# A change to a kernel

A Trainium2 kernel in raw Bass. Each change is traced through the code before it is run; then its result is given, and at the end why.

## The inputs

From the reference program:

~~~python
kernel_name = 'mk_lm_tower_d1_tok_ids1024_r4_347945'
~~~

The reference program's inputs, by name, type and shape:

~~~text
x: int32 [64, 256]
L0_tok_embed_table: float32 [32768, 256]
L0_attn_Wf: float32 [256, 256]
L0_attn_Wi: float32 [256, 256]
L0_attn_Wh: float32 [256, 256]
L0_ffn_fast_b: float32 [16, 16]
L0_ffn_w_fc: float32 [1024, 256]
L0_ffn_w_proj: float32 [256, 1024]
L0_ffn_u: float32 [1024, 16]
L0_ffn_v: float32 [16, 256]
L0_ffn_gate: float32 []
~~~

## The kernel

This version passes the check below. Parts that the changes do not touch are left out, as marked.

~~~python
from contextlib import ExitStack
import concourse.bass as bass
from concourse import mybir
ALU = mybir.AluOpType
ACT = mybir.ActivationFunctionType
AX = mybir.AxisListType.X
F32 = mybir.dt.float32
F16 = mybir.dt.float16
BF16 = mybir.dt.bfloat16
I32 = mybir.dt.int32
P = 128
SEQS, T = 64, 256
D = 256
V = 32768
HID = 1024
R = 16
CHUNK = 512
N = SEQS * T // CHUNK
TILES = CHUNK // P
KD = D // P
FC = HID // P
EPS = 1e-5
FMAX = 3.4028234663852886e38
EXPONENT = 0x7F800000
W_TOP = 2.0 ** 10
LOW_TOP = 2.0 ** 10
RELU_TOP = 2.0 ** 6
BLOCK = 32
B = P // BLOCK
FIRST_LOOP, LAST_LOOP = 5, N - 4
def build(nc, spill, ids, table, wf, wi, wh, fast_b, w_fc, w_proj, u, v, gate, out):
    ctx = ExitStack()
    with ctx:
        def sb(name, shape, dt=F32):
            return ctx.enter_context(nc.sbuf_tensor(name, shape, dt))
        def sem(name):
            return ctx.enter_context(nc.semaphore(name))
# ... lines 38 to 62 left out
        x_cols = [sb(f"x_cols{k}", [P, 2 - k, 2, TILES, KD, P], F16) for k in range(2)]
        forget = sb("forget", [P, KD, CHUNK])
        inp = sb("inp", [P, KD, CHUNK])
        cand_sig = sb("cand_sig", [P, KD, CHUNK])
        cand_lin = sb("cand_lin", [P, KD, CHUNK])
        cand = sb("cand", [P, KD, CHUNK])
        value = sb("value", [P, KD, CHUNK])
        hid = sb("hid", [P, KD, CHUNK])
        hid_blocks = sb("hid_blocks", [P, CHUNK])
        hid_rows = sb("hid_rows", [P, TILES, P])
        low = sb("low", [P, CHUNK], F16)
        relu = sb("relu", [P, FC // 2, 2, CHUNK])
# ... lines 75 to 124 left out
        turned = ctx.enter_context(nc.psum_tensor("turned", [P, 1024], F32))
        y_ps = ctx.enter_context(nc.psum_tensor("y_ps", [P, TILES, D], F32))
        bank = [ctx.enter_context(nc.psum_tensor(f"bank{k}", [P, CHUNK], F32)) for k in range(4)]
# ... lines 128 to 143 left out
        fc_ready, fc_turned, fc_copied, pj_ready, pj_turned, pj_copied, pj_spread = (sem(x) for x in (
            "fc_ready", "fc_turned", "fc_copied", "pj_ready", "pj_turned", "pj_copied", "pj_spread"))
        pool_passed, dve_passed, sp_passed = sem("pool_passed"), sem("dve_passed"), sem("sp_passed")
        raw_cleared = sem("raw_cleared")
        idx_set = sem("idx_set")
# ... lines 149 to 160 left out
        gate_done = sem("gate_done")
        gate_taken = sem("gate_taken")
        cand_ready = sem("cand_ready")
        value_ready = sem("value_ready")
        scanned = sem("scanned")
        hid_turned = sem("hid_turned")
        blocks_ready = sem("blocks_ready")
        blocks_spilled = sem("blocks_spilled")
        blocks_moved = [sem("blocks_moved_even"), sem("blocks_moved_odd")]
        h1_low = sem("h1_low")
        h1_ready = sem("h1_ready")
        low_done = sem("low_done")
        low_hi_ready = sem("low_hi_ready")
        low_ready = sem("low_ready")
        fc_done = sem("fc_done")
        relu_ready = sem("relu_ready")
        sq_ready = sem("sq_ready")
        sq_hi_ready = sem("sq_hi_ready")
        sq_lo_ready = sem("sq_lo_ready")
        y_done = sem("y_done")
        y_scaled = sem("y_scaled")
        out_ready = sem("out_ready")
        stored = [sem("stored_even"), sem("stored_odd")]
        def wait(eng, s, count):
            if not isinstance(count, int) or count > 0:
                eng.wait_ge(s, count)
        def pass_on(eng, passed, n):
            if not isinstance(n, int):
                eng.sem_inc(passed, 1)
        def steps(eng, step):
            for n in range(FIRST_LOOP):
                step(n, n // 2, n % 2)
            with eng.Fori(0, (LAST_LOOP + 1 - FIRST_LOOP) // 2) as i:
                step(i * 2 + FIRST_LOOP, i + FIRST_LOOP // 2, FIRST_LOOP % 2)
                step(i * 2 + FIRST_LOOP + 1, i + (FIRST_LOOP + 1) // 2, (FIRST_LOOP + 1) % 2)
            for n in range(LAST_LOOP + 1, N + 1):
                step(n, n // 2, n % 2)
        def known_below(n, limit):
            return not isinstance(n, int) or n < limit
        def x_part(k, par, part):
            return x_cols[k][:, par, part, :, :, :]
        block = ctx.enter_context(nc.Block())
        @block.sync
        def _(sp):
            sp.dma_start(ids_sb[:, :], ids.rearrange("b (h p) -> (b h) p", p=P)).then_inc(ids_in, 16)
            for g, w in enumerate((wf, wi, wh)):
                sp.dma_start(w_raw[:, 2 * g:2 * g + 2, :], w.rearrange("(h p) d -> p h d", p=P)).then_inc(w_in, 16)
            sp.dma_start(v_sb[:, :], v[:, :]).then_inc(low_in, 16)
            sp.dma_start(fb_sb[:, :], fast_b[:, :]).then_inc(low_in, 16)
            sp.dma_start(gate_sb[:, :], gate.partition_broadcast(P)).then_inc(low_in, 16)
            sp.dma_start(u_raw[:, :, :], u.rearrange("(g p) r -> p g r", p=P)).then_inc(low_in, 16)
            sp.dma_start(fc_raw[:, :, :], w_fc.rearrange("(g p) d -> p g d", p=P)).then_inc(fc_in, 16)
            sp.dma_start(pj_raw[:, :, :], w_proj.rearrange("(g p) f -> p g f", p=P)).then_inc(pj_in, 16)
            def turn_rows(k, c, par):
                for part, ready in enumerate((x_hi_ready[k], x_lo_ready[k])):
                    sp.wait_ge(ready, c + 1)
                    pass_on(sp, sp_passed, c)
                    sp.dma_start_transpose(x_part(k, par, part).rearrange("p j k t -> p (j k) t"),
                                           x_rows[k][:, part, :, :].rearrange("p j d -> p (j d)"))\
                        .then_inc(x_landed[k], 16)
            turn_rows(0, 0, 0)
            def store(c, par):
                first = sp.snap(c * CHUNK) if not isinstance(c, int) else c * CHUNK
                sp.wait_ge(out_ready, c + 1)
                sp.dma_start(out[bass.ds(first, CHUNK), :].rearrange("(j p) d -> p j d", p=P),
                             out_sb[:, par, :, :]).then_inc(stored[par], 16)
            def spill_blocks(c):
                sp.wait_ge(blocks_ready, c + 1)
                pass_on(sp, sp_passed, c)
                sp.dma_start(spill[:, :], hid_blocks[:, :]).then_inc(blocks_spilled, 16)
            def fetch_rows(c, par):
                sp.wait_ge(blocks_spilled, 16 * (c + 1))
                wait(sp, h1_low, c)
                pass_on(sp, sp_passed, c)
                rows = spill.rearrange("(i t) (j q c) -> i t j q c", t=BLOCK, j=TILES, q=B)
                for i in range(B):
                    sp.dma_start(hid_rows[:, :, BLOCK * i:BLOCK * (i + 1)],
                                 rows[i].rearrange("t j q c -> q t j c")).then_inc(blocks_moved[par], 16)
            def step(n, h, par):
                if not isinstance(n, int) or n > 0:
                    wait(sp, fc_done, FC * (n - 1))
                    pass_on(sp, sp_passed, n)
                    turn_rows(1, n - 1, 0)
                if known_below(n, N):
                    spill_blocks(n)
                    fetch_rows(n, par)
                if known_below(n, N - 1):
                    wait(sp, gate_done, 6 * n)
                    pass_on(sp, sp_passed, n)
                    turn_rows(0, n + 1, 1 - par)
                if not isinstance(n, int) or n > 1:
                    store(n - 2, par)
            steps(sp, step)
            store(N - 1, (N - 1) % 2)
            for s in stored:
                sp.wait_ge(s, 16 * (N // 2))
        @block.gpsimd
        def _(pool):
            pool.memset(ident[:, :], 0.0).then_inc(blank_ready, 1)
            pool.memset(minus_half[:, :], -0.5).then_inc(consts_ready, 1)
            pool.memset(plus_half[:, :], 0.5).then_inc(consts_ready, 1)
            pool.memset(ones[:, :], 1.0).then_inc(consts_ready, 1)
            pool.wait_ge(blank_ready, 1)
            pool.affine_select(out=ident[:, :], in_=ident[:, :], compare_op=ALU.not_equal, fill=1.0, base=0,
                               pattern=[[-1, P]], channel_multiplier=1).then_inc(ident_ready, 1)
            def clear(c, par):
                wait(pool, h0_ready, c - 1)
                pass_on(pool, pool_passed, c)
                pool.memset(rows_raw[:, par, :, :], 0.0).then_inc(raw_cleared, 1)
            def fetch_index(c, par):
                pool.tensor_copy(idx_now[:, par, :], idx_all[:, bass.ds(c * TILES, TILES)]).then_inc(idx_set, 1)
                pool.wait_ge(raw_cleared, c + 1)
                pool.wait_ge(idx_set, c + 1)
                pass_on(pool, pool_passed, c)
            def gather(c, par):
                for j in range(TILES):
                    pool.indirect_dma_start(
                        rows_raw[:, par, j, :], None, table,
                        bass.IndirectOffsetOnAxis(ap=idx_now[:, par, j:j + 1], axis=0),
                        bounds_check=V - 1, oob_is_err=False).then_inc(gathered[par], 16)
            def root(k, c):
                pool.wait_ge(moments_ready[k], TILES * (c + 1))
                wait(pool, normed_ready[k], TILES * c)
                pass_on(pool, pool_passed, c)
                pool.tensor_scalar(var_eps[k][:, :], moments[k][:, :, 1], EPS, None, ALU.add)\
                    .then_inc(var_ready[k], 1)
                pool.tensor_scalar(minus_mean[k][:, :], moments[k][:, :, 0], -1.0, None, ALU.mult)\
                    .then_inc(var_ready[k], 1)
                pool.wait_ge(var_ready[k], 2 * c + 2)
                pool.tensor_tensor(rstd[k][:, :], var_eps[k][:, :], minus_half[:, :], ALU.pow)\
                    .then_inc(rstd_set[k], 1)
                pool.wait_ge(rstd_set[k], c + 1)
                pool.tensor_tensor(shift[k][:, :], minus_mean[k][:, :], rstd[k][:, :], ALU.mult)\
                    .then_inc(rstd_ready[k], 1)
            clear(0, 0)
            clear(1, 1)
            pool.wait_ge(idx_ready, 1)
            for c in range(3):
                if c == 2:
                    root(0, 0)
                    clear(2, 0)
                fetch_index(c, c % 2)
                gather(c, c % 2)
            def step(n, h, par):
                start = isinstance(n, int) and n == 0
                first = isinstance(n, int) and n == 1
                if not start and not first:
                    root(1, n - 1)
                if known_below(n, N - 1) and not first:
                    root(0, n + 1)
                if known_below(n, N - 3):
                    clear(n + 3, 1 - par)
                    fetch_index(n + 3, 1 - par)
                    gather(n + 3, 1 - par)
                if start:
                    pool.wait_ge(a_summed, 1)
                    pool.tensor_tensor(a_norm[:, :], a_ss[:, :], plus_half[:, :], ALU.pow).then_inc(a_rooted, 1)
                    root(1, 0)
                    pool.wait_ge(u_scaled, 1)
                    pool.tensor_tensor(u_diag[:, :, :], ident[:, :].unsqueeze(1).to_broadcast([P, FC, P]),
                                       u_inv[:, :].unsqueeze(2).to_broadcast([P, FC, P]), ALU.mult)\
                        .then_inc(diag_ready, 1)
                if first:
                    root(0, 2)
            steps(pool, step)
        @block.scalar
        def _(act):
            act.wait_ge(fc_in, 16)
            for g in range(FC):
                act.activation(fc_a[:, g, :], fc_raw[:, g, :], ACT.Abs, accum_out=fc_s[:, 0, g:g + 1])\
                    .then_inc(abs_summed, 1)
            for b in range(3):
                act.wait_ge(w_turned, b + 1)
                act.activation(w_hi[:, :, :, :].rearrange("p k g e -> p (k g e)")[:, b * 512:(b + 1) * 512],
                               bank[b][:, :], ACT.Copy).then_inc(w_hi_ready, 1)
            act.wait_ge(pj_in, 16)
            for k in range(KD):
                act.activation(pj_a[:, k, :], pj_raw[:, k, :], ACT.Abs, accum_out=pj_s[:, 0, k:k + 1])\
                    .then_inc(abs_summed, 1)
            def normalise(k, c, rows):
                act.wait_ge(rstd_ready[k], c + 1)
                wait(act, x_hi_ready[k], c)
                wait(act, x_lo_ready[k], c)
                for j in range(TILES):
                    act.activation(normed[k][:, j, :], rows[:, j, :], ACT.Identity, bias=shift[k][:, j:j + 1],
                                   scale=rstd[k][:, j:j + 1]).then_inc(normed_ready[k], 1)
            def x_high(k, c):
                act.wait_ge(normed_ready[k], TILES * (c + 1))
                wait(act, x_landed[k], 32 * c)
                act.activation(x_rows[k][:, 0, :, :], normed[k][:, :, :], ACT.Copy).then_inc(x_hi_ready[k], 1)
            normalise(0, 0, h0[:, 0, :, :])
            x_high(0, 0)
            def low_high(m):
                act.wait_ge(low_done, m + 1)
                wait(act, fc_done, FC * m)
                act.activation(low[:, :], bank[0][:, :], ACT.Copy).then_inc(low_hi_ready, 1)
            def copy_fc(b):
                k, g = divmod(4 * b, FC)
                act.wait_ge(fc_turned, b + 1)
                act.activation(fc_t[:, k, g * P:(g + 4) * P], fc_area[b], ACT.Copy).then_inc(fc_copied, 1)
            def copy_proj(b):
                act.wait_ge(pj_turned, b + 1)
                act.activation(proj_t[:, 2 * b:2 * b + 2, :], y_ps[:, 2 * (b % 2):2 * (b % 2) + 2, :], ACT.Copy)\
                    .then_inc(pj_copied, 1)
            def evict(n, e, q, dst, func, bias=0.0):
                g = min(q, 2)
                act.wait_ge(gate_done, 6 * n + 3 * e + g + 1)
                if q == 0:
                    wait(act, scanned, 4 * (n - 1) + 2 * e + 2)
                if q == 1:
                    wait(act, value_ready, 2 * (n - 1) + e + 1)
                if q >= 2:
                    wait(act, cand_ready, 2 * (n - 1) + e + 1)
                act.activation(dst[:, e, :], bank[gate_bank[3 * e + g]][:, :], func, bias=bias,
                               scale=w_back[:, 2 * g + e:2 * g + e + 1]).then_inc(gate_taken, 1)
            def clip(m, f):
                p = f // 2
                act.wait_ge(fc_done, FC * m + f + 1)
                wait(act, sq_ready, 4 * (m - 1) + p + 1)
                wait(act, sq_hi_ready, 4 * (m - 1) + p + 1)
                act.activation(relu[:, p, f % 2, :], bank[fc_bank[f]][:, :], ACT.Relu,
                               scale=relu_scale[:, f:f + 1]).then_inc(relu_ready, 1)
            def square_high(m, p):
                act.wait_ge(relu_ready, FC * m + 2 * p + 2)
                wait(act, y_done, m)
                act.activation(sq_hi[:, 2 * p:2 * p + 2, :], relu[:, p, :, :], ACT.Square).then_inc(sq_hi_ready, 1)
            def square(m, p):
                act.wait_ge(relu_ready, FC * m + 2 * p + 2)
                wait(act, sq_lo_ready, 4 * (m - 1) + p + 1)
                act.activation(sq[:, p, :, :], relu[:, p, :, :], ACT.Square).then_inc(sq_ready, 1)
            def step(n, h, par):
                m = n - 1
                front = known_below(n, N)
                back = not isinstance(n, int) or n > 0
                start = isinstance(n, int) and n == 0
                first = isinstance(n, int) and n == 1
                late = back and not first
                if late:
                    normalise(1, m, h1[:, 1 - par, :, :])
                    x_high(1, m)
                if front:
                    evict(n, 0, 0, forget, ACT.Sigmoid)
                    if start:
                        act.wait_ge(fb_turned, 1)
                        act.activation(fb_t[:, :], y_ps[0:R, 2, 32:32 + R], ACT.Copy).then_inc(fb_ready, 1)
                    evict(n, 0, 1, inp, ACT.Sigmoid)
                    if start:
                        act.wait_ge(a_ready, 1)
                        act.activation(a_sb[:, :], y_ps[0:R, 1, :], ACT.Copy).then_inc(a_copied, 1)
                        act.activation(a_sq[:, :], y_ps[0:R, 1, :], ACT.Square, accum_out=a_ss[:, :])\
                            .then_inc(a_summed, 1)
                    evict(n, 0, 2, cand_sig, ACT.Sigmoid)
                    evict(n, 0, 3, cand_lin, ACT.Identity, 0.5)
                    if known_below(n, N - 1) and not first:
                        normalise(0, n + 1, h0[:, 1 - par, :, :])
                        x_high(0, n + 1)
                    evict(n, 1, 0, forget, ACT.Sigmoid)
                    evict(n, 1, 1, inp, ACT.Sigmoid)
                if back:
                    low_high(m)
                if first:
                    for b in range(2):
                        copy_fc(b)
                if front:
                    evict(n, 1, 2, cand_sig, ACT.Sigmoid)
                    evict(n, 1, 3, cand_lin, ACT.Identity, 0.5)
                if first:
                    for b in range(2, 4):
                        copy_fc(b)
                    for b in range(2):
                        act.wait_ge(u_turned, b + 1)
                        act.activation(low_u[:, b * 512:(b + 1) * 512], y_half[b], ACT.Copy)\
                            .then_inc(u_copied, 1)
                if back:
                    clip(m, 0)
                    clip(m, 1)
                    square_high(m, 0)
                    square(m, 0)
                    if first:
                        copy_proj(0)
                    clip(m, 2)
                    clip(m, 3)
                    if first:
                        copy_proj(1)
                        normalise(0, n + 1, h0[:, 1 - par, :, :])
                        x_high(0, n + 1)
                    clip(m, 4)
                    square_high(m, 1)
                    clip(m, 5)
                    square(m, 1)
                    if first:
                        copy_proj(2)
                    clip(m, 6)
                    clip(m, 7)
                    square_high(m, 2)
                    square(m, 2)
                    if first:
                        copy_proj(3)
                    square_high(m, 3)
                    square(m, 3)
                if start:
                    normalise(1, 0, h1[:, 0, :, :])
                    x_high(1, 0)
            steps(act, step)
        @block.tensor
        def _(pe):
            pe.wait_ge(ident_ready, 1)
            pe.wait_ge(ids_masked, 1)
            pe.transpose(y_ps[:, 0, 0:P], ids_f[:, 3, :], ident[:, :]).then_inc(ids_turned, 1)
# ... lines 470 to 473 left out
                    ins = pe.transpose(bank[b][:, q * P:(q + 1) * P], w_raw[:, g, k * P:(k + 1) * P], ident[:, :])
                ins.then_inc(w_turned, 1)
            def low_rank_product(p):
                if p == 0:
                    pe.wait_ge(low_in, 64)
                    pe.transpose(y_ps[0:R, 2, 32:32 + R], fb_sb[:, :], ident[0:R, 0:R]).then_inc(fb_turned, 1)
                if p == 1:
                    pe.wait_ge(fb_ready, 1)
                    pe.matmul(y_ps[0:R, 1, :], fb_t[:, :], v_sb[:, :], start=True, stop=True).then_inc(a_ready, 1)
                if p == 5:
                    pe.wait_ge(a_scaled, 2)
                    for k in range(KD):
                        pe.transpose(y_ps[:, 2, 64 + k * R:64 + (k + 1) * R], a_sb[:, k * P:(k + 1) * P],
                                     ident[0:R, 0:R]).then_inc(a_turned, 1)
                    pe.matmul(y_ps[:, 2, 0:R], a_nb[:, :], ident[0:R, 0:R], start=True, stop=True)\
                        .then_inc(anorm_spread, 1)
            def turn_bound():
                pe.wait_ge(bound_set, 1)
                pe.transpose(y_ps[:, 2, P:D], bound_b[:, :], ident[:, :]).then_inc(bound_spread, 1)
            def spread_proj_scale():
                pe.wait_ge(scales_set, KD)
                for k in range(KD):
                    ins = pe.matmul(y_ps[:, 3, k * P:(k + 1) * P], pj_b[:, k, :], ident[:, :], start=True, stop=True)
                ins.then_inc(pj_spread, 1)
            def turn_fc(b):
                if b >= 2:
                    pe.wait_ge(fc_copied, b - 1)
                for q in range(4):
                    k, g = divmod(4 * b + q, FC)
                    ins = pe.matmul(fc_area[b][:, q * P:(q + 1) * P], fc_b[:, g, k * P:(k + 1) * P], u_diag[:, g, :],
                                    start=True, stop=True)
                ins.then_inc(fc_turned, 1)
            def turn_u():
                for b in range(2):
                    pe.wait_ge(u_ready, b + 1)
                    for q in range(4):
                        ins = pe.transpose(y_half[b][:, q * P:(q + 1) * P],
                                           u_parts[:, 4 * b + q, :, :, :, :].rearrange("p a b c r -> p (a b c r)"),
                                           ident[:, :])
                    ins.then_inc(u_turned, 1)
            def turn_proj(b):
                pe.wait_ge(pj_ready, KD)
                if b < 2:
                    pe.wait_ge(u_copied, 2)
                else:
                    pe.wait_ge(pj_copied, b - 1)
                for f in range(2):
                    for k in range(KD):
                        ins = pe.transpose(y_ps[:, 2 * (b % 2) + f, k * P:(k + 1) * P],
                                           pj_raw[:, k, (2 * b + f) * P:(2 * b + f + 1) * P], ident[:, :])
                ins.then_inc(pj_turned, 1)
            def low_rank(n, m, front):
                pe.wait_ge(x_landed[1], 32 * (m + 1))
                if isinstance(n, int) and n == 1:
                    pe.wait_ge(low_a_ready, 1)
                if front:
                    pe.wait_ge(gate_taken, 8 * n + 1)
                else:
                    pe.wait_ge(relu_ready, FC * (n - 2) + 6)
                for k in range(KD):
                    for part in range(2):
                        ins = pe.matmul(bank[0][:, :], low_a[:, k, :], x_part(1, 0, part)[:, :, k, :],
                                        start=(k == 0 and part == 0), stop=(k == KD - 1 and part == 1))
                ins.then_inc(low_done, 1)
            def project(c):
                wait(pe, y_scaled, c)
                if isinstance(c, int) and c == 0:
                    pe.wait_ge(pj_copied, 4)
                for f in range(FC):
                    if f % 2 == 0:
                        pe.wait_ge(sq_hi_ready, 4 * c + f // 2 + 1)
                        pe.wait_ge(sq_lo_ready, 4 * c + f // 2 + 1)
                    for j in range(TILES):
                        for part in (sq_hi, sq_lo):
                            ins = pe.matmul(y_ps[:, j, :], part[:, f, j * P:(j + 1) * P], proj_t[:, f, :],
                                            start=(f == 0 and j % 2 == 0 and part is sq_hi),
                                            stop=(f == FC - 1 and part is sq_lo), skip_group_check=True)
                ins.then_inc(y_done, 1)
            def step(n, h, par):
                m = n - 1
                front = known_below(n, N)
                back = not isinstance(n, int) or n > 0
                if front:
                    pe.wait_ge(x_landed[0], 32 * (n + 1))
                    for p in range(6):
                        e, g = divmod(p, 3)
                        if p < 4:
                            wait(pe, relu_ready, FC * (n - 2) + (6, 7, 8, 5)[p])
                            if isinstance(n, int) and n == 1:
                                pe.wait_ge(gate_taken, 8)
                            if isinstance(n, int) and n == 0:
                                pe.wait_ge(w_lo_ready, 3)
                        else:
                            pe.wait_ge(gate_taken, 8 * n + (2, 4)[p - 4])
                        q = 2 * g + e
                        for k in range(KD):
                            for w in (w_hi, w_lo):
                                for part in range(2):
                                    ins = pe.matmul(bank[gate_bank[p]][:, :], w[:, k, q, :],
                                                    x_part(0, par, part)[:, :, k, :],
                                                    start=(k == 0 and w is w_hi and part == 0),
                                                    stop=(k == KD - 1 and w is w_lo and part == 1))
                        ins.then_inc(gate_done, 1)
                        if p == 2 and (not isinstance(n, int) or n > 1):
                            project(n - 2)
                        if back and p == 4:
                            low_rank(n, m, True)
                        if isinstance(n, int) and n == 0:
                            low_rank_product(p)
                        if isinstance(n, int) and (n, p) == (1, 4):
                            pe.wait_ge(h1_ready, 1)
                            pe.wait_ge(fc_ready, FC)
                            pe.wait_ge(diag_ready, 1)
                            for b in range(2):
                                turn_fc(b)
                elif back:
                    project(n - 2)
                    low_rank(n, m, False)
                if isinstance(n, int) and n == 1:
                    turn_bound()
                    spread_proj_scale()
                    for b in range(2, 4):
                        turn_fc(b)
                    turn_u()
                    pe.wait_ge(fc_copied, 4)
                    pe.wait_ge(u_copied, 2)
                    pe.wait_ge(u_ready, 2)
                for f in range(FC):
                    if back:
                        if f == 1:
                            pe.wait_ge(low_ready, m + 1)
                            pe.wait_ge(low_hi_ready, m + 1)
                        elif f > 3:
                            pe.wait_ge(relu_ready, FC * m + f - 3)
                        elif front:
                            pe.wait_ge(gate_taken, 8 * n + (5, 0, 6, 8)[f])
                        else:
                            pe.wait_ge(relu_ready, FC * (n - 2) + (5, 0, 7, 8)[f])
                        dst = bank[fc_bank[f]]
                        for k in range(KD):
                            for part in range(2):
                                pe.matmul(dst[:, :], fc_t[:, k, f * P:(f + 1) * P], x_part(1, 0, part)[:, :, k, :],
                                          start=(k == 0 and part == 0), stop=False)
                        if f == 0:
                            pe.wait_ge(low_ready, m + 1)
                        pe.matmul(dst[:, :], low_u[:, f * P:(f + 1) * P], low[:, :], start=False, stop=True)\
                            .then_inc(fc_done, 1)
                    if isinstance(n, int) and n == 1 and f in (1, 2, 4, 5):
                        turn_proj((1, 2, 4, 5).index(f))
                    if front and f == 4:
                        pe.wait_ge(scanned, 4 * (n + 1))
                        wait(pe, h1_ready, n)
                        for j in range(TILES):
                            ins = pe.transpose(turned_rows[:, j, P:D], hid[:, 1, j * P:(j + 1) * P], ident[:, :])
# ... lines 628 to 631 left out
        def _(dve):
            chain = [0]
            def mark(ins):
                chain[0] += 1
                return ins.then_inc(dve_chain, 1)
            def settle():
                dve.wait_ge(dve_chain, chain[0])
# ... lines 639 to 669 left out
            def guard(c, wait_h, par):
                dve.wait_ge(gathered[par], wait_h)
                wait(dve, h0_ready, c)
                dve.tensor_scalar(rows_fin[:, :, :], rows_raw[:, par, :, :], -FMAX, FMAX, ALU.max, ALU.min)\
                    .then_inc(raw_bounded, 1)
            def guard_sum(c, par):
                dve.wait_ge(raw_bounded, c + 1)
                dve.scalar_tensor_tensor(h0[:, par, :, :], rows_raw[:, par, :, :], 0.0, rows_fin[:, :, :],
                                         ALU.min, ALU.max).then_inc(h0_ready, 1)
            def measure(k, c, rows):
                for j in range(TILES):
                    dve.bn_stats(stats[k][:, j, :], rows[:, j, :]).then_inc(stats_ready[k], 1)
                dve.wait_ge(stats_ready[k], TILES * (c + 1))
                pass_on(dve, dve_passed, c)
                for j in range(TILES):
                    dve.bn_aggr(moments[k][:, j, :], stats[k][:, j, :]).then_inc(moments_ready[k], 1)
            def x_low(k, c):
                dve.wait_ge(x_hi_ready[k], c + 1)
                dve.tensor_tensor(x_rows[k][:, 1, :, :], normed[k][:, :, :], x_rows[k][:, 0, :, :], ALU.subtract)\
                    .then_inc(x_lo_ready[k], 1)
            def scale_low_rank():
                dve.wait_ge(a_rooted, 1)
                mark(dve.tensor_scalar(a_norm[:, :], a_norm[:, :], 2.0 ** -60, None, ALU.max))
                settle()
                mark(dve.tensor_scalar(a_pow[:, :], a_norm[:, :].bitcast(I32), EXPONENT, None, ALU.bitwise_and))
                settle()
                mark(dve.reciprocal(a_inv[:, :], a_pow[:, :].bitcast(F32)))
                settle()
                dve.wait_ge(consts_ready, 3)
                dve.wait_ge(a_copied, 1)
                dve.tensor_scalar(a_sb[:, :], a_sb[:, :], a_inv[:, :], LOW_TOP, ALU.mult, ALU.mult).then_inc(a_scaled, 1)
                dve.tensor_scalar(a_nb[:, :], ones[0:R, :], a_pow[:, :].bitcast(F32), None, ALU.mult).then_inc(a_scaled, 1)
# ... lines 702 to 714 left out
            def over_rank(column):
                return column.unsqueeze(2).to_broadcast([P, FC, R])
            def halve_scales(scales, summed, width):
                dve.wait_ge(abs_summed, summed)
                mark(dve.tensor_scalar(scales[:, 0, :], scales[:, 0, :], 1 / width, 1e-5, ALU.mult, ALU.max))
                settle()
                for q, half in ((1, 0.5), (2, -0.5)):
                    mark(dve.tensor_scalar(scales[:, q, :], scales[:, 0, :], half, None, ALU.mult))
                settle()
            def mark_below(weights, below, scales, parts):
                for g in parts:
                    mark(dve.tensor_scalar(below[:, g, :], weights[:, g, :], scales[:, 2, g:g + 1], None, ALU.is_lt))
            def make_ternary(weights, below, scales, ternary, parts, ready):
                settle()
                for g in range(parts):
                    dve.scalar_tensor_tensor(ternary[:, g, :], weights[:, g, :], scales[:, 1, g:g + 1],
                                             below[:, g, :], ALU.is_gt, ALU.subtract).then_inc(ready, 1)
# ... lines 732 to 755 left out
            def spread_scales():
                for k in range(KD):
                    dve.tensor_scalar(pj_b[:, k, :], ones[:, :], pj_s[:, 0, k:k + 1], None, ALU.mult)\
                        .then_inc(scales_set, 1)
            def split_u():
                dve.wait_ge(u_scaled, 1)
                mark(dve.scalar_tensor_tensor(u_1[:, :, :], u_1[:, :, :], 1 / LOW_TOP, over_rank(u_inv[:, :]),
                                              ALU.mult, ALU.mult))
                settle()
                mark(dve.tensor_copy(u_hi[:, :, :], u_1[:, :, :]))
                settle()
                for q in range(4):
                    mark(dve.tensor_copy(u_parts[:, :, q // 2, q % 2, 0, :], u_hi[:, :, :]))
                    mark(dve.tensor_tensor(u_parts[:, :, q // 2, q % 2, 1, :], u_1[:, :, :], u_hi[:, :, :], ALU.subtract))
                settle()
                dve.tensor_copy(bound_2[:, :], bound_1[:, :]).then_inc(u_ready, 1)
# ... lines 772 to 774 left out
                dve.wait_ge(pj_spread, 1)
                mark(dve.tensor_reduce(bound_2[:, :], y_ps[:, 2, P:D], AX, ALU.max))
                settle()
                mark(dve.tensor_scalar(bound_pow[:, :], bound_2[:, :].bitcast(I32), EXPONENT, None, ALU.bitwise_and))
                settle()
                mark(dve.tensor_scalar(grow[:, :], bound_pow[:, :].bitcast(F32), 1 / RELU_TOP, None, ALU.mult))
                settle()
                mark(dve.reciprocal(shrink[:, :], grow[:, :]))
                mark(dve.tensor_tensor(relu_scale[:, :], fc_s[:, 0, :], u_max[:, :], ALU.mult))
                settle()
                mark(dve.tensor_scalar(relu_scale[:, :], relu_scale[:, :], shrink[:, :], None, ALU.mult))
                mark(dve.tensor_tensor(grow[:, :], grow[:, :], grow[:, :], ALU.mult))
                settle()
                dve.tensor_scalar(proj_scale[:, :], y_ps[:, 3, :], grow[:, :], None, ALU.mult).then_inc(u_ready, 1)
            halve_scales(fc_s, FC, D)
            mark_below(fc_raw, fc_a, fc_s, range(2))
            guard(0, 64, 0)
            guard_sum(0, 0)
            dve.wait_ge(h0_ready, 1)
            measure(0, 0, h0[:, 0, :, :])
            for b in range(3):
                dve.wait_ge(w_hi_ready, b + 1)
                whole = [w[:, :, :, :].rearrange("p k g e -> p (k g e)")[:, b * 512:(b + 1) * 512] for w in (w_hi, w_lo)]
                dve.tensor_tensor(whole[1], bank[b][:, :], whole[0], ALU.subtract).then_inc(w_lo_ready, 1)
            guard(1, 64, 1)
            guard_sum(1, 1)
            x_low(0, 0)
            def square_low(m, p):
                dve.wait_ge(sq_ready, 4 * m + p + 1)
                dve.wait_ge(sq_hi_ready, 4 * m + p + 1)
                dve.tensor_tensor(sq_lo[:, 2 * p:2 * p + 2, :], sq[:, p, :, :],
                                  sq_hi[:, 2 * p:2 * p + 2, :], ALU.subtract).then_inc(sq_lo_ready, 1)
            def scale_output(c):
                dve.wait_ge(y_done, c + 1)
                wait(dve, out_ready, c)
                dve.wait_ge(u_ready, 2)
                dve.tensor_tensor(y_sb[:, :, :], y_ps[:, :, :],
                                  proj_scale[:, :].unsqueeze(1).to_broadcast([P, TILES, D]), ALU.mult)\
                    .then_inc(y_scaled, 1)
            def emit(c, h, par):
                wait(dve, stored[par], h * 16)
                dve.wait_ge(y_scaled, c + 1)
                dve.tensor_tensor(out_sb[:, par, :, :], y_sb[:, :, :], h1[:, par, :, :], ALU.add)\
                    .then_inc(out_ready, 1)
            def step(n, h, par):
                m = n - 1
                front = known_below(n, N)
                back = not isinstance(n, int) or n > 0
                start = isinstance(n, int) and n == 0
                first = isinstance(n, int) and n == 1
                ahead = known_below(n, N - 1)
                late = not isinstance(n, int) or n > 1
                def measure_next():
                    dve.wait_ge(h0_ready, n + 2)
                    measure(0, n + 1, h0[:, 1 - par, :, :])
                def candidate(e):
                    dve.wait_ge(gate_taken, 8 * n + 4 * e + 4)
                    dve.tensor_tensor(cand[:, e, :], cand_lin[:, e, :], cand_sig[:, e, :], ALU.max)\
                        .then_inc(cand_ready, 1)
                def weigh(e):
                    dve.wait_ge(cand_ready, 2 * n + e + 1)
                    wait(dve, scanned, 4 * (n - 1) + 2 * e + 2)
                    dve.tensor_tensor(value[:, e, :], inp[:, e, :], cand[:, e, :], ALU.mult)\
                        .then_inc(value_ready, 1)
                def scan(e):
                    dve.wait_ge(value_ready, 2 * n + e + 1)
                    if e == 0:
                        wait(dve, blocks_ready, n)
                    else:
                        wait(dve, hid_turned, n)
                    for s in range(CHUNK // T):
                        at = slice(s * T, (s + 1) * T)
                        dve.tensor_tensor_scan(hid[:, e, at], forget[:, e, at], value[:, e, at], 0.5,
                                               ALU.mult, ALU.add).then_inc(scanned, 1)
                def turn_blocks():
                    dve.wait_ge(scanned, 4 * n + 2)
                    wait(dve, blocks_moved[1 - par], 16 * B * (h + par))
                    dve.transpose(hid_blocks[:, :], hid[:, 0, :]).then_inc(blocks_ready, 1)
                if late:
                    square_low(n - 2, 0)
                    square_low(n - 2, 1)
                if ahead and not first:
                    measure_next()
                if late:
                    square_low(n - 2, 2)
                if late:
                    square_low(n - 2, 3)
                    x_low(1, m)
                if start:
                    mark_below(fc_raw, fc_a, fc_s, range(2, FC))
                    make_ternary(fc_raw, fc_a, fc_s, fc_b, FC, fc_ready)
                if front:
                    candidate(0)
                    weigh(0)
                if start:
                    scale_low_rank()
                if first:
                    split_u()
                if late:
                    scale_output(n - 2)
                if front:
                    scan(0)
                    turn_blocks()
                if late:
                    emit(n - 2, h - 1, par)
                if back:
                    dve.wait_ge(low_hi_ready, m + 1)
                    dve.tensor_tensor(low[64:P, :], bank[0][64:P, :], low[64:P, :], ALU.subtract)\
                        .then_inc(low_ready, 1)
                if first:
                    set_output_scales()
                elif ahead:
                    x_low(0, n + 1)
                if front:
                    candidate(1)
                    weigh(1)
                if first:
                    mark_below(pj_raw, pj_a, pj_s, range(KD))
                if front:
                    scan(1)
                if start:
                    split_low_rank()
                if first:
                    make_ternary(pj_raw, pj_a, pj_s, pj_raw, KD, pj_ready)
                    measure_next()
                if known_below(n, N - 2):
                    guard(n + 2, 64 * (h + 2), par)
                if first:
                    x_low(0, n + 1)
                if front:
                    dve.wait_ge(blocks_moved[par], 16 * B * (h + 1))
                    dve.tensor_tensor(h1[:, par, :, 0:P], hid_rows[:, :, :], h0[:, par, :, 0:P], ALU.add)\
                        .then_inc(h1_low, 1)
                    dve.wait_ge(hid_turned, n + 1)
                    dve.tensor_tensor(h1[:, par, :, P:D], turned_rows[:, :, P:D], h0[:, par, :, P:D], ALU.add)\
                        .then_inc(h1_ready, 1)
                    dve.wait_ge(h1_low, n + 1)
                    dve.wait_ge(h1_ready, n + 1)
                    measure(1, n, h1[:, par, :, :])
                if known_below(n, N - 2):
                    guard_sum(n + 2, par)
                if start:
                    x_low(1, 0)
                    halve_scales(pj_s, FC + KD, HID)
                    scale_u()
                    spread_scales()
            steps(dve, step)
            for p in range(4):
                square_low(N - 1, p)
            scale_output(N - 1)
            emit(N - 1, (N - 1) // 2, (N - 1) % 2)
def kernel(x, L0_tok_embed_table, L0_attn_Wf, L0_attn_Wi, L0_attn_Wh, L0_ffn_fast_b, L0_ffn_w_fc, L0_ffn_w_proj,
           L0_ffn_u, L0_ffn_v, L0_ffn_gate):
    import numpy as np
    import concourse.bacc as bacc
    from concourse.bass_utils import run_bass_kernel_spmd
    nc = bacc.Bacc("TRN2", target_bir_lowering=False, num_devices=1)
    given = {
        "ids": x, "table": L0_tok_embed_table, "wf": L0_attn_Wf, "wi": L0_attn_Wi, "wh": L0_attn_Wh,
        "fast_b": L0_ffn_fast_b, "w_fc": L0_ffn_w_fc, "w_proj": L0_ffn_w_proj, "u": L0_ffn_u, "v": L0_ffn_v,
        "gate": np.asarray(L0_ffn_gate).reshape(1, 1),
    }
    arrays = {name: np.ascontiguousarray(a) for name, a in given.items()}
    aps = [nc.dram_tensor(name, a.shape, mybir.dt.from_np(a.dtype), kind="ExternalInput").ap()
           for name, a in arrays.items()]
    out = nc.dram_tensor("out", (SEQS * T, D), F32, kind="ExternalOutput").ap()
    spill = nc.dram_tensor("spill", (P, CHUNK), F32, kind="Internal").ap()
    build(nc, spill, *aps, out)
    result = run_bass_kernel_spmd(nc, [arrays], core_ids=[0])
    return result.results[0]["out"].reshape(SEQS, T, D)
~~~

## The check

Each version is built for the chip and then run in the instruction-level simulator with its race detector on. The run must end, and the outputs must be finite and agree with the reference within bounds. A version can fail by a data race, a semaphore race, a deadlock, NaN or inf, wrong values, a read of memory that it has not written, or a refusal by the build. The simulator fills memory that was never written with NaN and refuses most reads of bytes that still belong to an earlier tile.

## Change 1, to the kernel above

~~~diff
--- before.py
+++ after.py
@@ -399,7 +399,8 @@
                     normalise(1, m, h1[:, 1 - par, :, :])
                     x_high(1, m)
                 if front:
-                    evict(n, 0, 0, forget, ACT.Sigmoid)
+                    evict(n, 0, 2, cand_sig, ACT.Sigmoid)
+                    evict(n, 0, 3, cand_lin, ACT.Identity, 0.5)
                     if start:
                         act.wait_ge(fb_turned, 1)
                         act.activation(fb_t[:, :], y_ps[0:R, 2, 32:32 + R], ACT.Copy).then_inc(fb_ready, 1)
@@ -409,8 +410,7 @@
                         act.activation(a_sb[:, :], y_ps[0:R, 1, :], ACT.Copy).then_inc(a_copied, 1)
                         act.activation(a_sq[:, :], y_ps[0:R, 1, :], ACT.Square, accum_out=a_ss[:, :])\
                             .then_inc(a_summed, 1)
-                    evict(n, 0, 2, cand_sig, ACT.Sigmoid)
-                    evict(n, 0, 3, cand_lin, ACT.Identity, 0.5)
+                    evict(n, 0, 0, forget, ACT.Sigmoid)
                     if known_below(n, N - 1) and not first:
                         normalise(0, n + 1, h0[:, 1 - par, :, :])
                         x_high(0, n + 1)
@@ -527,7 +527,7 @@
                 if isinstance(n, int) and n == 1:
                     pe.wait_ge(low_a_ready, 1)
                 if front:
-                    pe.wait_ge(gate_taken, 8 * n + 1)
+                    pe.wait_ge(gate_taken, 8 * n + 4)
                 else:
                     pe.wait_ge(relu_ready, FC * (n - 2) + 6)
                 for k in range(KD):
@@ -564,7 +564,7 @@
                             if isinstance(n, int) and n == 0:
                                 pe.wait_ge(w_lo_ready, 3)
                         else:
-                            pe.wait_ge(gate_taken, 8 * n + (2, 4)[p - 4])
+                            pe.wait_ge(gate_taken, 8 * n + (3, 2)[p - 4])
                         q = 2 * g + e
                         for k in range(KD):
                             for w in (w_hi, w_lo):
@@ -828,17 +828,20 @@
                     dve.wait_ge(h0_ready, n + 2)
                     measure(0, n + 1, h0[:, 1 - par, :, :])
                 def candidate(e):
-                    dve.wait_ge(gate_taken, 8 * n + 4 * e + 4)
+                    dve.wait_ge(gate_taken, 8 * n + (2, 8)[e])
                     dve.tensor_tensor(cand[:, e, :], cand_lin[:, e, :], cand_sig[:, e, :], ALU.max)\
                         .then_inc(cand_ready, 1)
                 def weigh(e):
                     dve.wait_ge(cand_ready, 2 * n + e + 1)
+                    if e == 0:
+                        dve.wait_ge(gate_taken, 8 * n + 3)
                     wait(dve, scanned, 4 * (n - 1) + 2 * e + 2)
                     dve.tensor_tensor(value[:, e, :], inp[:, e, :], cand[:, e, :], ALU.mult)\
                         .then_inc(value_ready, 1)
                 def scan(e):
                     dve.wait_ge(value_ready, 2 * n + e + 1)
                     if e == 0:
+                        dve.wait_ge(gate_taken, 8 * n + 4)
                         wait(dve, blocks_ready, n)
                     else:
                         wait(dve, hid_turned, n)
@@ -870,12 +873,11 @@
                     scale_low_rank()
                 if first:
                     split_u()
-                if late:
-                    scale_output(n - 2)
                 if front:
                     scan(0)
                     turn_blocks()
                 if late:
+                    scale_output(n - 2)
                     emit(n - 2, h - 1, par)
                 if back:
                     dve.wait_ge(low_hi_ready, m + 1)
~~~

### Trace

1. Hunks in order.
 - ACT `step`: `evict(n, 0, 2, ...)` and `evict(n, 0, 3, ...)` move ahead of the `fb_turned` block. `evict(n, 0, 0, forget, ...)` moves behind the `a_sb`/`a_sq` block.
 - PE `low_rank`: the `gate_taken` wait goes from 8n+1 to 8n+4 (bank[0]).
 - PE gates p=4, 5: the `gate_taken` waits go from (2, 4) to (3, 2).
 - DVE `candidate`: waits 8n+2 and 8n+8. `weigh(0)` gains 8n+3 (`inp`); `scan(0)` gains 8n+4 (`forget`).
 - DVE `step`: `scale_output(n - 2)` moves behind `scan(0)` and `turn_blocks()` (`y_ps`, `y_sb`, `y_scaled`).

2. New `gate_taken` numbering per step: 1 cand_sig e0, 2 cand_lin e0, 3 inp e0, 4 forget e0, 5 forget e1, 6 inp e1, 7 cand_sig e1, 8 cand_lin e1. All increments come from ACT, whose queue is strict FIFO per the Trainium skill's PSUM page.

3. Do the bank-reuse waits match? The `gate_bank` definition is left out. The old waits (2 for p=4, 4 for p=5, 1 for low rank on bank[0]) fit p=4 reusing the bank of p=1, p=5 that of p=2, and low rank that of p=0. In the new numbering these are released at 3, 2 and 4, which are the new constants. The FC waits (5, 0, 6, 8) name e1 evictions whose positions did not move. The renumbering is consistent.

4. Do the DVE readers wait enough? `candidate(0)` reads cand_sig and cand_lin: counts 1 and 2, wait 8n+2. `weigh(0)` reads `inp[:, 0]`: count 3, wait 8n+3. `scan(0)` reads `forget[:, 0]`: count 4, wait 8n+4. `candidate(1)` waits for 8n+8, as before. Each read is covered.

5. Can ACT now wait for something PE produces only after ACT moves on? Take n=0.
 PE loops p from 0 to 5; each p ends with `ins.then_inc(gate_done, 1)` and then `low_rank_product(p)`.
 - p=0: `gate_done` becomes 1. The `fb_sb` transpose raises `fb_turned` to 1.
 - p=1: `gate_done` becomes 2. Then `pe.wait_ge(fb_ready, 1)` comes ahead of the `a_ready` matmul.
 - p=2 follows in PE program order, and only it takes `gate_done` to 3.

6. ACT at n=0, after `normalise(0, 0, ...)` and `x_high(0, 0)`: `late` is false, so the first front instruction is `evict(0, 0, 2, cand_sig, ...)`. There g=2, and `act.wait_ge(gate_done, 6 * n + 3 * e + g + 1)` asks for 3. Behind it stand `evict(0, 0, 3)`, also asking for 3, then `act.wait_ge(fb_turned, 1)` and the activation that writes `fb_t` and does `.then_inc(fb_ready, 1)`.
 So ACT stops with `gate_done` at 2 until p=2 runs, while PE stops at p=1 until `fb_ready` is 1. Each holds what the other needs.

7. Could anything else break the cycle? In the printed code `fb_ready` is incremented only by the ACT copy into `fb_t`, and `gate_done` only by the PE gate loop. Some DVE and PE lines are left out, but PE cannot be past its own wait, and `fb_t` has its one printed writer on ACT. An ACT wait holds the instructions behind it. Before the change, `evict(0, 0, 0)` asked for `gate_done` 1, already met by p=0, so `fb_ready` came before p=2 was required. The cycle is new, and it is independent of timing.

8. Remaining places, briefly. Moving `inp` and its `a_ready` block ahead of `forget` adds no second cycle: `a_ready` is raised at p=1, and p=4 needs count 3, which is inp. In later steps there is no `fb` block: PE reaches p=2 without needing any eviction of that step, so cand_sig first is satisfiable.
 For `scale_output`: `scan(0)` needs only evictions and older DVE or transpose work; `turn_blocks()` needs the previous step's moved blocks. PE's `project(n - 1)` waits for `y_scaled` one step later. `emit` still follows with `dve.wait_ge(y_scaled, c + 1)`. No fault appears there.

9. Weighing: the waits after the renumbering are right, but in the prologue step ACT waits for `gate_done` 3 and PE for `fb_ready` 1, with each increment queued behind the other's wait. This happens on every schedule, before any output is stored, and ahead of anything else suspected. The forecast is a hang at n=0.

Verdict before the run: it deadlocks (chance of passing: 3 in 100).

### Result

The version deadlocked.

~~~text
DeadlockException: Deadlock detected!
simulate(): machine quiescent with 57 timeline(s) still parked — deadlock:
  core 0 I-1942: parked on SemWait { wait: SyncWait { sync_type: semaphore, id: 117, ant_name: Some("fb_ready"), wait_mode: sem_ge_imm, wait_value: Some(1), wait_reg: None }, receive_overhead_ns: 29 }
  core 0 I-1960: parked on Device
~~~

## Trying a fix

Steps 5 and 6 found this fault. I-1942 is parked on fb_ready, id 117, wait_value 1: the PE wait at p=1. I-1960 says only "parked on Device"; the other 55 of the 57 timelines are not shown. The fb_t copy must precede the first count-3 eviction.

~~~diff
--- before.py
+++ after.py
@@ -400,9 +400,9 @@
                     x_high(1, m)
                 if front:
-                    evict(n, 0, 2, cand_sig, ACT.Sigmoid)
-                    evict(n, 0, 3, cand_lin, ACT.Identity, 0.5)
                     if start:
                         act.wait_ge(fb_turned, 1)
                         act.activation(fb_t[:, :], y_ps[0:R, 2, 32:32 + R], ACT.Copy).then_inc(fb_ready, 1)
+                    evict(n, 0, 2, cand_sig, ACT.Sigmoid)
+                    evict(n, 0, 3, cand_lin, ACT.Identity, 0.5)
                     evict(n, 0, 1, inp, ACT.Sigmoid)
                     if start:
~~~

`fb_turned` is raised after p=0 without any eviction, so ACT can raise `fb_ready` and PE can reach p=2, which meets the count of 3. The `gate_taken` numbering stays as changed. `a_ready` needs only p=1, and p=4 gets count 3 from `inp`. The moved `scale_output` still precedes the next `project`. What remains is a race hidden until now, perhaps in left-out lines; the printed reuse waits cover their buffers, so a pass is likely. Chance of passing: 90 in 100.

The patched version passed the check.

The pass confirms that the cycle is gone and that the renumbered waits and the moved `scale_output` hold together in the simulator; none was tested alone, and the patched version was not run on a chip. The patch cures the fault, giving up only evictions ahead of the `fb_t` copy at n=0. "must precede" is too strong: on PE, moving the `if p == 1:` branch to p=2 would likely do too.

## Why change 1 failed

The rule is program order on an in-order engine: an increment cannot be issued while an earlier wait on that engine is unmet. The Trainium skill's PSUM page makes the ACT queue strict FIFO and keeps the matmuls of PE, which may pull only weight loads ahead, in program order, and its hang page lists unsatisfiable semaphore waits as a cause of hangs, so a chip would hang too.

The trace in hindsight. The first forecast, a hang at n=0, was right, and steps 5 and 6 decided it. Step 3 inferred the bank pairing from the old constants, since `gate_bank` is not printed, and said so; the new waits (3, 2) and 4 agree with the new eviction order. The failing run stopped in n=0 and could not test steps 3, 4 and 8 in later steps. The patched version keeps the renumbered waits and the moved `scale_output`, and its pass bears those steps out together, not each alone.

To carry over. When a wait is moved ahead of an increment on an in-order engine, check whether the producer of the awaited count must first wait, directly or through other engines, for that increment. A block that runs only in the first step counts as well.
